# A change to a kernel

A Trainium2 kernel in raw Bass. Each change is traced through the code before it is run; then its result is given, and at the end why.

## The inputs

From the reference program:

~~~python
kernel_name = 'mk_conv_preact_d2_conv_nchw512_6231d8'
~~~

The reference program's inputs, by name, type and shape:

~~~text
x: float32 [16, 512, 32, 32]
L0_conv_q_w: float32 [512, 512]
L0_conv_kv_w: float32 [1024, 512]
L0_conv_dw_w: float32 [512, 1, 3, 3]
L0_conv_dw_b: float32 [512]
L0_conv_bn_gamma: float32 [512]
L0_conv_bn_beta: float32 [512]
L0_conv_bn_mean: float32 [512]
L0_conv_bn_var: float32 [512]
L0_conv_pw_w: float32 [512, 512, 1, 1]
L0_conv_pw_b: float32 [512]
L0_conv_proj_w: float32 [512, 512]
L0_conv_proj_b: float32 [512]
L0_conv_enh1_w: float32 [512, 512]
L0_conv_enh1_b: float32 [512]
L0_conv_enh2_w: float32 [512, 512]
L0_conv_enh2_b: float32 [512]
L1_conv_bias: float32 [512]
L1_conv_up_filter: float32 [12]
L1_conv_down_filter: float32 [12]
~~~

## The kernel

This version passes the check below. Parts that the changes do not touch are left out, as marked.

~~~python
from contextlib import ExitStack
import concourse.bass as bass
from concourse import mybir
F32 = mybir.dt.float32
F32R = mybir.dt.float32r
I32 = mybir.dt.int32
U32 = mybir.dt.uint32
ALU = mybir.AluOpType
ACT = mybir.ActivationFunctionType
AX = mybir.AxisListType
P = 128
B, C, H, W = 16, 512, 32, 32
N = H * W
CT = C // P
NT = N // P
HALF = 512
HEADS, POOL = 8, 7
AG = POOL * POOL
PAIR = 2 * AG
AGS = HEADS * AG
HD = C // HEADS
SCALE = float(HD) ** -0.5
GROUP = C // 32
GN_EPS, BN_EPS = 1e-5, 1e-5
SLOPE, CLAMP, ROOT2 = 0.2, 256.0, 2.0 ** 0.5
# ... lines 26 to 28 left out
MR, MC = 4, 8
PHASES = (2 * H + TAPS - 2) // 2
WH, WW = MR + 5, MC + 5
WIN_N = WH * WW
PT_N = 4 * MR * MC
ROWS, COLS = range(0, PHASES, MR), range(0, PHASES, MC)
PADH = 5 + ROWS[-1] + MR
SPANS = [(max(0, n - 5), max(0, 5 - n), min(W, n + MC) - max(0, n - 5)) for n in COLS]
PATCHES = [(m, n) for m in ROWS for n in COLS]
# ... lines 38 to 45 stand in the diff
NORM_PARTS = 6
COLS_AT = {ROWS_AT + POOL: (0, 1, 2), ROWS_AT + POOL + 1: (3, 4), ROWS_AT + POOL + 2: (5, 6)}
POOL_XT = (3, 5, 7)
# ... lines 49 to 54 left out
Z_AT = {ITEMS * pair + SECTION_PATCHES[z][-1] // 2 + 2: (pair, z) for pair in range(2) for z in range(3)}
Z_LAST = (1, 2)
def z_bank(pair, z, c):
    return 2 * ((3 * pair + z) % 2) + c
def down_part(p):
# ... lines 60 to 62 left out
    return (z, slice(k_lo - first, k_hi - first), slice(l_lo, l_hi),
            slice(k_lo - k0, k_hi - k0), slice(l_lo - l0, l_hi - l0))
def build(nc, x, wq, wk, wvT, pwT, projT, proj, w1T, w2T, dw_w, dw_b, bn_g, bn_b, bn_m, bn_v, pw_b,
          proj_b, enh1_b, enh2_b, bias, up_f, down_f, out, agent_dram, filt_dram):
    with ExitStack() as ctx:
        def sb(name, shape, dt=F32):
            return ctx.enter_context(nc.sbuf_tensor(name, shape, dt))
        def overlay(name, shape):
            with nc.sbuf_tensor(name, shape, F32) as full:
                pass
            return full, sb(name + "_r", shape, F32R)
        def sem(name):
            return ctx.enter_context(nc.semaphore(name))
        w_q, w_k, w_vT, w_projT, w_p1 = [sb(n, [P, CT, C]) for n in ("w_q", "w_k", "w_vT", "w_projT", "w_p1")]
# ... lines 77 to 83 stand in the diff
        par = sb("par", [P, 8, CT])
        tapb = sb("tapb", [P, CT])
        b1p = sb("b1p", [P, CT])
        area = sb("area", [P, POOL, POOL])
        xin = sb("xin", [P, CT, N])
        xn, xn_r = overlay("xn", [P, CT, N])
        x2, x2_r = overlay("x2", [P, CT, N])
        reg_m, reg_m_r = overlay("reg_m", [P, HEADS // 2, C])
# ... lines 92 to 97 left out
        mix_out = prep[0:AG, MIX:MIX + C]
        mix_in = prep[:, MIX + C:MIX + C + CT * AG].rearrange("p (t i j) -> p t i j", i=POOL, j=POOL)
        pwo = prep[:, AGS + 3 * CT * AG:AGS + 4 * CT * AG].rearrange("p (t a) -> p t a", a=AG)
        xwin, reg_f = overlay("xwin", [P, RING, C])
        f_hi = reg_f[0:PAIR]
        reg_a, reg_a_r = overlay("reg_a", [P, NT * C + NT * AGS + 3 * CT * AGS])
        def part(start, *shape, of=reg_a):
            n = 1
            for k in shape:
                n *= k
            names = "abcd"[:len(shape)]
            return of[:, start:start + n].rearrange(f"p ({' '.join(names)}) -> p {' '.join(names)}",
                                                       **dict(zip(names, shape)))
        xT, pT = part(0, NT, C), part(NT * C, NT, AGS)
        pxT = part(NT * (C + AGS), CT, AGS)
        g_k_hi, g_q_hi = [part(NT * (C + AGS) + k * CT * AGS, CT, AGS, of=reg_a_r) for k in (1, 2)]
        g_k_lo = reg_m_r[:].rearrange("p t c -> p (t c)")[:, AGS:AGS + CT * AGS].rearrange("p (t a) -> p t a", t=CT)
        x_ring = [reg_f[:, 0:2], reg_f[:, 2:4], part(NT * (C + AGS), 2, C, of=reg_a_r)]
        BAND_N = PADH * WW
        XPAD = CT * len(COLS) * BAND_N
        xpad_run = part(0, CT, len(COLS), BAND_N)
        xpad = part(0, CT, len(COLS), BAND_N).rearrange("p t n (h w) -> p t n h w", w=WW)
        LOW = 2 * len(COLS) * BAND_N
        f_lo = part(LOW, CT, C, of=reg_a_r)[0:PAIR]
        m_lo = part(LOW + CT * C, CT, C, of=reg_a_r)[0:PAIR]
# ... lines 123 to 128 stand in the diff
        qT_hi = reg_y_r[:, CT * N:2 * CT * N].rearrange("p (n t s) -> p n t s", n=NT, t=4)
        qT_lo = x2_r[:].rearrange("p c (h t s) -> p (c h) t s", h=2, t=4)
        kmax_run, ksum_run = reg_y[:, 0:AGS], reg_y[:, AGS:2 * AGS]
        qp = reg_y[:, 2 * AGS:6 * AGS].rearrange("p (s a) -> p s a", s=4)
        g_q_lo = reg_y_r[:, 6 * AGS:(6 + CT) * AGS].rearrange("p (t a) -> p t a", t=CT)
        YPT = RING * HALF
        rowsum = reg_y[:, YPT:YPT + CT * POOL * W].rearrange("p (t i w) -> p t i w", t=CT, i=POOL)
        CPAD = YPT + CT * POOL * W
# ... lines 137 to 142 stand in the diff
        at_in = reg_y[0:PAIR, ATI:ATI + CT * P].rearrange("p (t d) -> p t d", t=HEADS // 2)
        kmax = sb("kmax", [PAIR, HEADS // 2])
        ones = sb("ones", [P, 1])
        krec = sb("krec", [PAIR, HEADS // 2])
        qmax, qsum = sb("qmax", [P, 2, HEADS]), sb("qsum", [P, 2, HEADS])
        bns = sb("bns", [P, CT, 2, 6])
        stat = sb("stat", [P, CT, 2])
        gs = sb("gs", [P, CT, 2])
        small = sb("small", [P, 8, CT])
        nv, ny, nt1, nt2 = [small[:, k, :] for k in range(4)]
        rstd, shift = [small[:, 4 + k, :] for k in range(2)], [small[:, 6 + k, :] for k in range(2)]
        idle = [sb(f"idle{j}", [P, 8]) for j in range(2)]
        carried = [0, 0]
        fzero = x2[0:2, 1, HALF:HALF + FILT]
        frow = [x2[0:WIN_N, 2, 2 * MR * j:2 * MR * j + 2 * MR] for j in range(2)]
        fcol = [x2[0:WIN_N, 3, 2 * MC * j:2 * MC * j + 2 * MC] for j in range(2)]
        psum = ctx.enter_context(nc.psum_tensor("psum", [P, 8, HALF], F32))
# ... lines 160 to 166 left out
        v_op, v_tap, v_p1, v_b1, v_dn, v_bias = [sem(n) for n in ("v_op", "v_tap", "v_p1", "v_b1", "v_dn", "v_bias")]
# ... lines 168 to 177 left out
        pw_ready, pwo_ready = sem("pw_ready"), sem("pwo_ready")
        at_stored, at_loaded, at_turned, at_ready = sem("at_stored"), sem("at_loaded"), sem("at_turned"), sem("at_ready")
# ... lines 180 to 185 stand in the diff
        sk_made, sT_ready, kmax_run_ready = sem("sk_made"), sem("sT_ready"), sem("kmax_run_ready")
        kmax_turned, kmax_ready, kmax_spread = sem("kmax_turned"), sem("kmax_ready"), sem("kmax_spread")
# ... lines 188 to 200 left out
        win_made, win_ready = sem("win_made"), sem("win_ready")
        up_made, relu_ready, up_read = sem("up_made"), sem("relu_ready"), sem("up_read")
# ... lines 203 to 210 left out
        def row(v):
            return v.rearrange("(a n) -> a n", a=1)
# ... lines 213 to 224 stand in the diff
            return reg_y_r[:, 6 * AGS + HALF * k:6 * AGS + HALF * k + HALF]
        def pT_ring(n, k):
            if n % 4 < 2:
                return part(NT * (C + AGS) + AGS * (2 * (n % 4) + k), AGS, of=reg_a_r)
            return g_k_lo[:, 2 * (n % 4 - 2) + k, :]
        def xT_low_part(eng, n):
            return eng.tensor_tensor(xT_ring(n, 1), xT[:, n, :], xT_ring(n, 0).bitcast(F32), ALU.subtract)
# ... lines 232 to 234 left out
        def _(sp):
            def load_x(i, first=False):
                for t in range(CT):
                    sp.dma_start(xin[:, t, :], x[i].rearrange("(t p) n -> t p n", p=P)[t])\
                        .then_inc(x_first[t] if first else x_loaded, 16)
            def load_pw():
                sp.dma_start(w_pwT, tiles(pwT)).then_inc(pw_load, 16)
            def mix_bounce(i):
                sp.wait_ge(mix_ready, i + 1)
                sp.dma_start(agent_dram[1].rearrange("(a c) -> a c", a=AG), mix_out).then_inc(mix_stored, 16)
                sp.wait_ge(mix_stored, 16 * i + 16)
                sp.dma_start(mix_in.rearrange("p t i j -> p t (i j)"),
                             agent_dram[1].rearrange("(t p a) -> p t a", t=CT, p=P)).then_inc(mix_loaded, 16)
            def agent_bounce(i, first=False):
                sp.wait_ge(pwo_ready, i + 1)
                sp.dma_start(agent_dram[0].rearrange("(t p a) -> p t a", t=CT, p=P), pwo).then_inc(at_stored, 16)
                sp.wait_ge(at_stored, 16 * i + 16)
                if not first:
                    sp.wait_ge(at_turned, i)
                for hh in range(2):
                    src = agent_dram[0].rearrange("(t h i d) -> h i t d", t=HEADS // 2, h=2, i=AG)[hh]
                    sp.dma_start(at_in[AG * hh:AG * hh + AG, :, HD * hh:HD * hh + HD], src).then_inc(at_loaded, 16)
            def store(b, pair, half):
                sp.wait_ge(z_ready, 12 * b + 6 * pair + (4 if half == 0 else 6))
                for c in range(2):
                    t = 2 * pair + c
                    sp.dma_start(out[b].rearrange("(t p) n -> t p n", p=P)[t, :, HALF * half:HALF * half + HALF],
                                 x2[:, t, HALF * half:HALF * half + HALF]).then_inc(x2_moved, 16)
            load_x(0, first=True)
            sp.wait_ge(pool_setup, 1)
            sp.dma_start(m_bias[0:AG, :], row(proj_b).broadcast_to([AG, C])).then_inc(row_load, 16)
            sp.dma_start(x2[0:AG, 0, 0:C], row(enh2_b).broadcast_to([AG, C])).then_inc(x2_moved, 16)
            sp.dma_start(filt_dram, fzero).then_inc(f_store, 16)
            sp.wait_ge(f_store, 16)
            for j, f in enumerate((up_f, down_f)):
                sp.dma_start(filt_dram[j:j + 1, 16:16 + TAPS], row(f)).then_inc(f_store, 16)
            sp.wait_ge(f_store, 48)
            for j in range(2):
                for dst, start, steps in ((frow[j], 10, [[2, WH], [0, WW], [1, 2 * MR]]),
                                          (fcol[j], 2, [[0, WH], [2, WW], [1, 2 * MC]])):
                    sp.dma_start(dst,
                                 bass.AP(tensor=filt_dram.tensor, offset=FILT * j + start, ap=steps)).then_inc(f_load, 16)
            mix_bounce(0)
# ... lines 278 to 291 stand in the diff
                    mix_bounce(b + 1)
                store(b, 1, 0)
# ... lines 294 to 296 left out
            with sp.Fori(0, B - 1, 1) as b:
                image(b, True)
            image(B - 1, False)
            sp.wait_ge(x2_moved, 16 + 16 * 8 * B)
        @block.gpsimd
        def _(pool):
            links = [0]
            def link(ins, base, carried=True):
                links[0] += 1
                ins.then_inc(pchain, 1)
                pool.wait_ge(pchain, base + links[0])
                if not carried:
                    carry(pool, 0)
            pool.memset(ident[:], 0.0)
# ... lines 311 to 316 stand in the diff
            for i, (r0, r1) in enumerate(WIN):
                for par_j in range(2):
# ... lines 319 to 321 left out
            link(pool.affine_select(out=ident[:], in_=ident[:], compare_op=ALU.not_equal, fill=1.0, base=0,
                                    pattern=[[-1, P]], channel_multiplier=1), 0)
# ... lines 324 to 342 stand in the diff
                    ins = pool.tensor_scalar(pooled[:, t], pooled[:, t], rstd[0][:, t:t + 1],
                                             shift[0][:, t:t + 1], ALU.mult, ALU.add)
                ins.then_inc(pn_ready, 1)
                pool.wait_ge(mix_loaded, 16 * i + 16)
                carry(pool, 0)
                link(pool.memset(cpad, 0.0), base, carried=False)
                for t in range(CT):
                    ins = pool.tensor_copy(cpad[:, t, 1:1 + POOL, 1:1 + POOL], mix_in[:, t])
                link(ins, base)
                pool.wait_ge(v_tap, 1)
                for k in range(9):
                    win = cpad[:, :, k // 3:k // 3 + POOL, k % 3:k % 3 + POOL]
                    tap = tapw[:, :, k:k + 1].rearrange("p t (a b) -> p t a b", a=1).broadcast_to([P, CT, POOL, POOL])
                    if k == 0:
                        link(pool.tensor_tensor(conv, win, tap, ALU.mult), base)
                    else:
                        link(pool.tensor_tensor(ctmp, win, tap, ALU.mult), base)
                        link(pool.tensor_tensor(conv, conv, ctmp, ALU.add), base)
                c3 = conv.rearrange("p t i j -> p t (i j)")
                tb = tapb[:].rearrange("p (t o) -> p t o", o=1).broadcast_to([P, CT, AG])
                link(pool.tensor_tensor(c3, c3, tb, ALU.add), base, carried=False)
                pool.tensor_scalar(c3, c3, 0.0, None, ALU.max).then_inc(conv_ready, 1)
            agent_conv(0, 0)
            assert links[0] == PCHAIN_BEFORE, ("PCHAIN_BEFORE", links[0])
            def image(b, ahead):
                links[0] = 0
                base = PCHAIN_BEFORE + PCHAIN_IMAGE * b
                for n in range(NT):
                    pool.wait_ge(qrec_ready, NT * b + n + 1)
                    e = qp[:, n % 4, :].rearrange("p (h a) -> p h a", h=HEADS)
                    r = qsum[:, n % 2, :].rearrange("p (h o) -> p h o", o=1).broadcast_to([P, HEADS, AG])
                    pool.tensor_tensor(e, e, r, ALU.mult).then_inc(qp_ready, 1)
# ... lines 375 to 390 left out
                carry(pool, 0)
                border(0)
                border(1)
                for i in range(8):
                    nh, f = i // 4, i % 4
                    cs = slice(HALF * nh, HALF * nh + HALF)
                    pool.wait_ge(h1_full, 8 * b + i + 1)
# ... lines 398 to 408 stand in the diff
                image(b, True)
            image(B - 1, False)
        @block.scalar
        def _(act):
            def copy(out_, in_, scale=1.0):
                return act.activation(out_, in_, ACT.Copy, scale=scale)
            def norm_x(i, t):
                act.wait_ge(norm_ready, i + 1)
                act.activation(xn[:, t, :], xin[:, t, :], ACT.Identity, scale=rstd[0][:, t:t + 1],
                               bias=shift[0][:, t:t + 1]).then_inc(xn_ready, 1)
            def turn_agents(i):
                act.wait_ge(at_turned, i + 1)
                copy(at_bd, psum[:, 1, 0:AGS].rearrange("p (t a) -> p t a", a=PAIR), SCALE).then_inc(at_ready, 1)
            def g_copy(i, g):
                act.wait_ge(g_made, 8 * i + g + 1)
                copy((g_k_hi if g < CT else g_q_hi)[:, g % CT, :], psum[:, 4 + g % 4, 0:AGS]).then_inc(g_high, 1)
            def x_split(i, n):
# ... lines 426 to 429 left out
                copy(ring(n, 0), xn[:, :, token_tile(n)]).then_inc(x_high, 1)
# ... lines 431 to 433 left out
            for dst, src, loaded in ((pw_in, proj, p1_load), (p1_in, w1T, p1_load), (w_pwT, pwT, pw_load), (w_k[:], wk, kq_load),
                                     (w_q[:], wq, kq_load), (w_vT[:], wvT, v_load), (w_projT[:], projT, proj_load),
                                     (w2_in, w2T, w2_load)):
                act.dma_start(dst, tiles(src)).then_inc(loaded, 16)
# ... lines 438 to 444 left out
            def image(b, ahead):
                def xT_copy(n):
                    act.wait_ge(xT_made, NT * b + n + 1)
                    copy(xT[:, n, :], psum[:, 4, :]).then_inc(xT_ready[0], 1)
                def sT_copy(n):
                    act.wait_ge(sk_made, NT * b + n + 1)
                    copy(pT[:, n, :], psum[:, n % 2, 0:AGS]).then_inc(sT_ready, 1)
# ... lines 452 to 457 left out
                def xT_split(n):
# ... lines 459 to 463 left out
                    copy(xT_ring(n, 0), xT[:, n, :]).then_inc(xT_high, 1)
                def p_split(n):
                    act.wait_ge(kexp_ready, NT * b + n + 1)
                    copy(pT_ring(n, 0), pT[:, n, :]).then_inc(p_high, 1)
                def px_copy(t):
                    act.wait_ge(px_made, 4 * b + t + 1)
                    copy(pxT[:, t, :], psum[:, PX_BANKS[t], 0:AGS]).then_inc(px_ready, 1)
                def qT_copy(n):
                    act.wait_ge(qT_made, NT * b + n + 1)
                    copy(qT_hi[0:PAIR, n], psum[0:PAIR, 6, :].rearrange("p (t n) -> p t n", t=4))\
# ... lines 474 to 500 left out
                for t in range(4):
                    act.wait_ge(f_made, 4 * b + t + 1)
                    copy(f_hi[:, t, :], psum[0:PAIR, 4 + t, :], krec[:, t:t + 1]).then_inc(f_ready, 1)
                for t in range(1, 4):
                    act.wait_ge(m_made, 4 * b + t + 1)
                    copy(m_hi[:, t, :], psum[0:PAIR, t, :], krec[:, t:t + 1]).then_inc(m_high, 1)
                for i in range(8):
                    nh, f = i // 4, i % 4
                    act.wait_ge(h1_made, 8 * b + i + 1)
                    act.activation(h1_hi[:, f, HALF * nh:HALF * nh + HALF], psum[:, (4 + i) % 8, :], ACT.Relu,
                                   bias=b1p[:, f:f + 1]).then_inc(h1_ready, 1)
                def pad(t, n):
                    c0, at, cn = SPANS[n]
                    act.activation(xpad[:, t, n, 5:5 + H, at:at + cn],
                                   x2[:, t, :].rearrange("p (h w) -> p h w", h=H)[:, :, c0:c0 + cn],
                                   ACT.Identity, scale=rstd[1][:, t:t + 1], bias=shift[1][:, t:t + 1])\
                        .then_inc(xpad_ready[0], 1)
                act.wait_ge(norm1_ready, 2 * b + 1)
                for n in range(len(COLS)):
# ... lines 520 to 526 stand in the diff
                        .then_inc(relu_ready, 1)
                win_copy(0)
                win_copy(1)
                relu(0)
                for s in range(STEPS):
                    if s + 2 < STEPS:
                        win_copy(s + 2)
                    if s + 1 < STEPS:
# ... lines 535 to 554 left out
        def _(dve):
            links = [0]
            def link(ins, base, carried=True):
                links[0] += 1
                ins.then_inc(chain, 1)
                dve.wait_ge(chain, base + links[0])
                if not carried:
                    carry(dve, 1)
            def rsqrt(v, y, base, part=None):
                a, c = nt1[:, 0:v.shape[1]], nt2[:, 0:v.shape[1]]
                if part in (None, 0):
                    link(dve.tensor_scalar(a.bitcast(U32), v.bitcast(U32), 1, None, ALU.logical_shift_right), base)
                    link(dve.tensor_scalar(y.bitcast(I32), a.bitcast(I32), -1.0, float(0x5F3759DF), ALU.mult, ALU.add), base)
                    link(dve.tensor_scalar(v, v, -0.5, None, ALU.mult), base)
                for step in range(1, 4):
                    if part in (None, step):
                        link(dve.tensor_tensor(a, y, v, ALU.mult), base)
                        link(dve.tensor_tensor(c, a, y, ALU.mult), base)
                        link(dve.scalar_tensor_tensor(y, c, 1.5, y, ALU.add, ALU.mult), base)
            def bn_stats(src, t, half):
                return dve.bn_stats(bns[:, t, half, :], src[:, t, HALF * half:HALF * half + HALF])
            def channel_stats(tiles_, base, ready):
                for t in tiles_:
                    ins = dve.bn_aggr(stat[:, t, :], bns[:, t])
                ts = slice(tiles_[0], tiles_[-1] + 1)
                link(ins, base)
                link(dve.tensor_tensor(nt1[:, 0:len(tiles_)], stat[:, ts, 0], stat[:, ts, 0], ALU.mult), base)
                dve.tensor_tensor(stat[:, ts, 1], stat[:, ts, 1], nt1[:, 0:len(tiles_)], ALU.add).then_inc(ready, 1)
            def group_norm(made, i, bank, which, tiles_, base, ready, part=None):
                n = len(tiles_)
                ts = slice(tiles_[0], tiles_[-1] + 1)
                if part in (None, 0):
                    dve.wait_ge(made, i + 1)
                    dve.tensor_copy(gs[:, ts, :].rearrange("p t s -> p (t s)"), psum[:, bank, 0:2 * n])\
# ... lines 589 to 591 left out
                    link(dve.scalar_tensor_tensor(nv[:, 0:n], gs[:, ts, 1], GN_EPS, nt1[:, 0:n], ALU.add, ALU.subtract), base)
                if part is None:
                    rsqrt(nv[:, 0:n], rstd[which][:, ts], base)
                elif 1 <= part <= 4:
                    rsqrt(nv[:, 0:n], rstd[which][:, ts], base, part - 1)
                if part in (None, NORM_PARTS - 1):
                    dve.scalar_tensor_tensor(shift[which][:, ts], gs[:, ts, 0], -1.0, rstd[which][:, ts], ALU.mult, ALU.mult)\
                        .then_inc(ready, 1)
            def pool_rows(i_img, i):
                r0, r1 = WIN[i]
                src = xin[:].rearrange("p t (h w) -> p t w h", h=H)[:, :, :, r0:r1]
                return dve.tensor_reduce(rowsum[:, :, i, :], src, AX.X, ALU.add)
# ... lines 604 to 607 left out
            def mix_copy(i, bank):
                dve.wait_ge(mix_made, i + 1)
                dve.tensor_copy(mix_out, psum[0:AG, bank, :]).then_inc(mix_ready, 1)
            def pwo_copy(i, bank, first=False):
# ... lines 612 to 614 left out
                dve.tensor_tensor(pwo, psum[:, bank, 0:CT * AG].rearrange("p (t a) -> p t a", t=CT),
                                  par[:, 5, :].rearrange("p (t o) -> p t o", o=1).broadcast_to([P, CT, AG]), ALU.add)\
                    .then_inc(pwo_ready, 1)
            def x_rest(i, n):
                dve.wait_ge(x_high, NT * i + n + 1)
                dve.tensor_tensor(ring(n, 1), xn[:, :, token_tile(n)], ring(n, 0).bitcast(F32), ALU.subtract)\
                    .then_inc(x_low, 1)
            def g_rest(i, g):
                dve.wait_ge(g_high, 8 * i + g + 1)
                hi, lo = (g_k_hi, g_k_lo) if g < CT else (g_q_hi, g_q_lo)
                dve.tensor_tensor(lo[:, g % CT, :], psum[:, 4 + g % 4, 0:AGS], hi[:, g % CT, :].bitcast(F32), ALU.subtract)\
# ... lines 626 to 643 left out
            link(dve.tensor_tensor(ny, ny, par[:, 1, :], ALU.mult), 0)
            link(dve.tensor_tensor(nt1, par[:, 0, :], par[:, 3, :], ALU.subtract), 0)
            link(dve.tensor_tensor(nt1, nt1, ny, ALU.mult), 0)
            link(dve.tensor_tensor(tapb[:], nt1, par[:, 2, :], ALU.add), 0)
            dve.tensor_tensor(tapw[:], tapw[:], ny.rearrange("p (t o) -> p t o", o=1).broadcast_to([P, CT, 9]),
                              ALU.mult).then_inc(v_tap, 1)
            mix_copy(0, 7)
            for t in range(CT):
                dve.wait_ge(pe_p1, t + 1)
                dve.tensor_copy(w_p1[:, t, :], psum[:, t, :]).then_inc(v_p1, 1)
# ... lines 654 to 665 stand in the diff
            pwo_copy(0, 5, first=True)
            dve.wait_ge(pe_dn, 1)
            dve.tensor_copy(op_dn[:].rearrange("p a b -> p (a b)"), psum[:, 6, 0:WIN_N]).then_inc(v_dn, 1)
            dve.wait_ge(w2_load, 16)
            link(dve.tensor_copy(flat(w_2T_hl[:, 0]), flat(w2_in)), 0)
            dve.tensor_tensor(flat(w_2T_hl[:, 1]), flat(w2_in), flat(w_2T_hl[:, 0]).bitcast(F32), ALU.subtract).then_inc(w_split, 1)
# ... lines 672 to 675 left out
            assert links[0] == CHAIN_BEFORE, ("CHAIN_BEFORE", links[0])
            def image(b, ahead):
                links[0] = 0
                base = CHAIN_BEFORE + CHAIN_IMAGE * b
# ... lines 680 to 690 left out
                def k_sub(n):
                    if n == 0:
                        dve.wait_ge(kmax_spread, b + 1)
                    dve.tensor_tensor(pT[:, n, :], pT[:, n, :], psum[:, 1, 0:AGS], ALU.subtract).then_inc(ksub_ready, 1)
# ... lines 695 to 697 left out
                def q_sub(n):
# ... lines 699 to 701 left out
                    dve.tensor_tensor(qp[:, n % 4, :].rearrange("p (h a) -> p h a", h=HEADS), s,
                                      qmax[:, n % 2, :].rearrange("p (h o) -> p h o", o=1).broadcast_to([P, HEADS, AG]),
                                      ALU.subtract).then_inc(qsub_ready, 1)
# ... lines 705 to 711 left out
                def qT_rest(n):
                    hi, src = qT_hi[0:PAIR, n], psum[0:PAIR, 6 + n % 2, :].rearrange("p (t n) -> p t n", t=4)
                    if n % 2:
                        dve.wait_ge(qT_made, NT * b + n + 1)
                        dve.tensor_copy(hi, src).then_inc(qT_ready[1], 1)
                    dve.wait_ge(qT_ready[n % 2], 4 * b + n // 2 + 1)
                    dve.tensor_tensor(qT_lo[0:PAIR, n], src, hi.bitcast(F32), ALU.subtract).then_inc(qT_low, 1)
# ... lines 719 to 765 left out
                for hh in range(2):
                    r, c = slice(HD * hh, HD * hh + HD), slice(AG * hh, AG * hh + AG)
# ... lines 768 to 772 left out
                def rest(low, high, src, t, ready, n):
                    dve.wait_ge(ready, n)
                    return dve.scalar_tensor_tensor(low[:, t, :], src, krec[:, t:t + 1], high[:, t, :].bitcast(F32),
                                                    ALU.mult, ALU.subtract)
# ... lines 777 to 779 left out
                link(dve.scalar_tensor_tensor(m_tmp, psum[0:PAIR, 0, :], krec[:, 0:1], m_bias[:], ALU.mult, ALU.add), base)
                link(dve.tensor_copy(m_hi[:, 0, :], m_tmp), base)
                link(dve.tensor_tensor(m_lo[:, 0, :], m_tmp, m_hi[:, 0, :].bitcast(F32), ALU.subtract), base, carried=False)
# ... lines 783 to 792 left out
                def pad(t, n):
                    c0, at, cn = SPANS[n]
                    dve.tensor_scalar(xpad[:, t, n, 5:5 + H, at:at + cn],
                                      x2[:, t, :].rearrange("p (h w) -> p h w", h=H)[:, :, c0:c0 + cn],
                                      rstd[1][:, t:t + 1], shift[1][:, t:t + 1], ALU.mult, ALU.add)\
                        .then_inc(xpad_ready[1], 1)
                for i in range(NT):
                    t, cs = i // 2, slice(HALF * (i % 2), HALF * (i % 2) + HALF)
                    dve.wait_ge(o_made, NT * b + i + 1)
                    dve.tensor_tensor(x2[:, t, cs], psum[:, (4 + i) % 8, :], xin[:, t, cs], ALU.add).then_inc(x2_ready, 1)
                    if i:
                        dve.wait_ge(x2_ready, NT * b + i)
                        ins = bn_stats(x2, (i - 1) // 2, (i - 1) % 2)
# ... lines 806 to 814 left out
                link(bn_stats(x2, CT - 1, 1), base, carried=False)
                channel_stats(range(2, CT), base, stat1_ready)
                def leaky(s):
# ... lines 818 to 823 stand in the diff
                    dve.tensor_scalar(y, y, CLAMP / ROOT2, -CLAMP / ROOT2, ALU.min, ALU.max).then_inc(y_ready, 1)
                def z_add(pair, z):
                    dve.wait_ge(z_made, 6 * b + 3 * pair + z + 1)
                    if z:
                        dve.wait_ge(z_ready, 12 * b + 6 * pair + 2 * z)
                    r0, r1 = SECTION_ROWS[z]
                    for c in range(2):
# ... lines 831 to 836 stand in the diff
                        z_add(*Z_AT[s])
                    if 0 <= s - NORM1_AT < NORM_PARTS:
                        group_norm(gstat1_ready, 2 * b + 1, 3, 1, range(2, CT), base, norm1_ready, s - NORM1_AT)
# ... lines 840 to 868 left out
                if ahead:
# ... lines 870 to 873 left out
                    assert links[0] == CHAIN_IMAGE, ("CHAIN_IMAGE", links[0])
# ... lines 875 to 878 left out
        def _(pe):
            def mm(out_, lhsT, rhs, start, stop, **kw):
                return pe.matmul(out_, lhsT, rhs, start=start, stop=stop, **kw)
            def mm3(out_, a_hi, a_lo, b_hi, b_lo, first, last):
                mm(out_, a_hi, b_lo, first, False)
                mm(out_, a_lo, b_hi, False, False)
                return mm(out_, a_hi, b_hi, False, last)
            def group_stats(i, bank, tiles_, ready, made):
                pe.wait_ge(ready, i + 1)
                ts = slice(tiles_[0], tiles_[-1] + 1)
                mm(psum[:, bank, 0:2 * len(tiles_)], gmean[:], stat[:, ts, :].rearrange("p t s -> p (t s)"), True, True)\
                    .then_inc(made, 1)
            def mix(i, bank):
                pe.wait_ge(pn_ready, i + 1)
                for t in range(CT):
                    ins = mm(psum[0:AG, bank, P * t:P * t + P], pooled[:, t].rearrange("p i j -> p (i j)"), ident[:],
                             True, True)
                ins.then_inc(mix_made, 1)
            def pointwise(i, bank):
                pe.wait_ge(pw_load, 16 * (i + 1))
                pe.wait_ge(conv_ready, i + 1)
                for o in range(CT):
                    for k in range(CT):
                        ins = mm(psum[:, bank, AG * o:AG * o + AG], w_pwT[:, k, P * o:P * o + P],
                                 conv[:, k].rearrange("p i j -> p (i j)"), k == 0, k == CT - 1)
                ins.then_inc(pw_ready, 1)
            def turn_agents(i):
                pe.wait_ge(at_loaded, 32 * (i + 1))
                for t in range(HEADS // 2):
                    ins = pe.transpose(psum[:, 1, PAIR * t:PAIR * t + PAIR], at_in[:, t, :], ident[0:PAIR, 0:PAIR])
                ins.then_inc(at_turned, 1)
            def fold_agents(i, prior):
                pe.wait_ge(at_ready, i + 1)
                for g in range(8):
                    prior(g)
                    w = w_k if g < CT else w_q
                    for t in range(HEADS // 2):
                        ins = mm(psum[:, 4 + g % 4, PAIR * t:PAIR * t + PAIR], w[:, t, P * (g % CT):P * (g % CT) + P],
# ... lines 917 to 922 left out
            for m in range(CT):
                for k in range(CT):
                    ins = mm(psum[:, m, :], pw_in[:, k, P * m:P * m + P], p1_in[:, k, :], k == 0, k == CT - 1)
                ins.then_inc(pe_p1, 1)
            pe.wait_ge(par_load, 16 * 9)
            for m in range(CT):
                for k in range(CT):
                    ins = mm(psum[:, 6, m:m + 1], p1_in[:, k, P * m:P * m + P], par[:, 7, k:k + 1], k == 0, k == CT - 1)
# ... lines 931 to 933 left out
            pe.wait_ge(v_op, 1)
            pe.transpose(psum[:, 6, 0:WIN_N], x2[0:WIN_N, 1, 0:PT_N], ident[0:WIN_N, 0:WIN_N]).then_inc(pe_dn, 1)
# ... lines 936 to 946 left out
                if g >= 4:
                    pe.wait_ge(g_low, g - 3)
# ... lines 949 to 954 stand in the diff
                def k_scores(n):
                    if n >= 2:
                        pe.wait_ge(sT_ready, NT * b + n - 1)
                    pe.wait_ge(x_low, NT * b + n + 1)
                    for k in range(CT):
                        ins = mm3(psum[:, n % 2, 0:AGS], ring(n, 0)[:, k, :], ring(n, 1)[:, k, :],
                                  g_k_hi[:, k, :], g_k_lo[:, k, :], k == 0, k == CT - 1)
                    ins.then_inc(sk_made, 1)
                def turn_max():
                    pe.wait_ge(kmax_run_ready, b + 1)
                    for t in range(4):
                        ins = pe.transpose(psum[0:PAIR, 0, P * t:P * t + P], kmax_run[:, PAIR * t:PAIR * t + PAIR], ident[:])
                    ins.then_inc(kmax_turned, 1)
                def spread_max():
                    pe.wait_ge(kmax_ready, b + 1)
                    for t in range(4):
                        ins = mm(psum[:, 1, PAIR * t:PAIR * t + PAIR], kmax[:, t:t + 1].broadcast_to([PAIR, P]),
                                 ident[0:PAIR, 0:PAIR], True, True)
                    ins.then_inc(kmax_spread, 1)
                def turn_x(n):
# ... lines 975 to 978 left out
                    for k in range(CT):
                        ins = pe.transpose(psum[:, 4 + n % 2, P * k:P * k + P], xn[:, k, token_tile(n)], ident[:])
                    ins.then_inc(xT_made, 1)
                def q_scores(n):
# ... lines 983 to 986 left out
                    for k in range(CT):
                        ins = mm3(psum[:, 2 + n % 2, 0:AGS], ring(n, 0)[:, k, :], ring(n, 1)[:, k, :],
                                  g_q_hi[:, k, :], g_q_lo[:, k, :], k == 0, k == CT - 1)
                    ins.then_inc(sq_made, 1)
                def aggregate_x(n):
# ... lines 992 to 1000 left out
                    for t in range(CT):
                        ts = slice(P * t, P * t + P)
                        ins = mm3(psum[:, PX_BANKS[t], 0:AGS], xT_ring(n, 0)[:, ts], xT_ring(n, 1)[:, ts],
# ... lines 1004 to 1008 left out
                def turn_q(n):
# ... lines 1010 to 1012 left out
                    for t in range(4):
                        ins = pe.transpose(psum[0:PAIR, 6 + n % 2, P * t:P * t + P],
                                           qp[:, n % 4, PAIR * t:PAIR * t + PAIR], ident[:])
# ... lines 1016 to 1034 left out
                for t in range(4):
                    for k in range(CT):
                        ins = mm(psum[:, 0, PAIR * t:PAIR * t + PAIR], w_vT[:, k, P * t:P * t + P],
# ... lines 1038 to 1040 left out
                for t in range(4):
                    ins = mm(psum[0:PAIR, 1, t:t + 1], ksum_run[:, PAIR * t:PAIR * t + PAIR], ones[:], True, True)
                ins.then_inc(ksum_made, 1)
                pe.wait_ge(agg_ready, b + 1)
                for t in range(4):
# ... lines 1046 to 1049 left out
                    mm(psum[0:PAIR, 4 + t, :], agg[:, t, :], w_p1[:, t, :], True, True).then_inc(f_made, 1)
                for t in range(4):
# ... lines 1052 to 1055 left out
                    mm(psum[0:PAIR, t, :], agg[:, t, :], w_projT[:, t, :], True, True).then_inc(m_made, 1)
                for i in range(8):
# ... lines 1058 to 1065 left out
                    ns, fs = slice(4 * nh, 4 * nh + 4), slice(P * f, P * f + P)
                    for t in range(4):
                        ins = mm3(psum[:, (4 + i) % 8, :], f_hi[:, t, fs], f_lo[:, t, fs],
                                  qT_hi[0:PAIR, ns, t, :], qT_lo[0:PAIR, ns, t, :], t == 0, t == 3)
                    ins.then_inc(h1_made, 1)
                for i in range(NT):
# ... lines 1072 to 1074 left out
                    bank = psum[:, (4 + i) % 8, :]
                    for t in range(4):
                        mm3(bank, qT_hi[0:PAIR, i, t, :], qT_lo[0:PAIR, i, t, :], m_hi[:, t, :], m_lo[:, t, :], t == 0, False)
                    for k in range(CT):
                        ts = slice(P * i, P * i + P)
                        ins = mm3(bank, h1_hi[:, k, ts], h1_lo[:, k, ts], w_2T_hl[:, 0, k, :], w_2T_hl[:, 1, k, :],
                                  False, k == CT - 1)
                    ins.then_inc(o_made, 1)
                    if i == 5:
                        pe.wait_ge(x2_ready, NT * b + 4)
                        group_stats(2 * b, 7, range(2), stat1_ready, gstat1_ready)
# ... lines 1086 to 1091 stand in the diff
                        for c in range(2):
                            at = P * (2 * j + c)
                            ins = pe.transpose(psum[0:WIN_N, 4 + s % 2, at:at + P],
                                               xpad_run[:, 2 * pair + c, n // MC, WW * m:WW * (m + WH)], ident[:])
                    ins.then_inc(win_made, 1)
                def up(s):
# ... lines 1098 to 1105 stand in the diff
                    for j in range(2):
                        p = 2 * item + j
                        z, ks, ls, ws, wl = down_part(p)
                        first, last = p == SECTION_PATCHES[z][0], p == SECTION_PATCHES[z][-1]
                        if first and 3 * pair + z >= 2:
                            pe.wait_ge(z_ready, 12 * b + 2 * (3 * pair + z) - 2)
                        if first and (pair, z) == (0, 1):
                            pe.wait_ge(gs_read[1], 2 * b + 2)
                        if first and (pair, z) == (1, 0) and ahead:
                            pe.wait_ge(gs_read[0], b + 2)
                        if first and (pair, z) == (1, 1) and ahead:
                            pe.wait_ge(mix_ready, b + 2)
                        for c in range(2):
                            out_ = psum[:, z_bank(pair, z, c), :].rearrange("p (k l) -> p k l", l=W)[:, ks, ls]
                            at = P * (2 * j + c)
                            ins = mm(out_, ypt[:, s % RING, at:at + P], op_dn[:, ws, wl], first, last, skip_group_check=True)
                        if last:
                            ins.then_inc(z_made, 1)
                pe.wait_ge(border_ready, CT * b + 2)
                for j in range(2):
# ... lines 1126 to 1132 stand in the diff
                        pe.wait_ge(x2_ready, NT * b + NT)
                    if s + 2 == ITEMS:
                        pe.wait_ge(border_ready, CT * (b + 1))
                        for j in range(2):
                            pe.wait_ge(xpad_ready[j], 2 * len(COLS) * (b + 1))
                    if s + 2 < STEPS:
                        cut(s + 2)
                    if s + 1 < STEPS:
# ... lines 1141 to 1155 left out
                        pointwise(b + 1, 0)
                    if s == TURN_AT:
                        turn_agents(b + 1)
# ... lines 1159 to 1165 stand in the diff
                            pe.wait_ge(g_low, 8 * (b + 1) + g - 3)
                    fold_agents(b + 1, prior)
# ... lines 1168 to 1170 left out
def kernel(**inputs):
# ... lines 1172 to 1177 left out
    arrays = {
        "x": a("x").reshape(B, C, N),
        "wq": a("L0_conv_q_w"), "wk": kv[:C], "wvT": kv[C:].T,
        "pwT": a("L0_conv_pw_w").reshape(C, C).T,
        "projT": a("L0_conv_proj_w").T, "proj": a("L0_conv_proj_w"),
        "w1T": a("L0_conv_enh1_w").T, "w2T": a("L0_conv_enh2_w").T,
        "dw_w": a("L0_conv_dw_w").reshape(C, 9), "dw_b": a("L0_conv_dw_b"),
# ... lines 1185 to 1188 left out
        "bias": a("L1_conv_bias"), "up_f": a("L1_conv_up_filter")[::-1], "down_f": a("L1_conv_down_filter"),
# ... lines 1190 to 1193 left out
    out = nc.dram_tensor("out", (B, C, N), F32, kind="ExternalOutput").ap()
    agent_dram = nc.dram_tensor("agent_scratch", (2, C * AG), F32, kind="Internal").ap()
# ... lines 1196 to 1198 left out
    return got.reshape(B, C, H, W)
~~~

## The check

Each version is built for the chip and then run in the instruction-level simulator with its race detector on. The run must end, and the outputs must be finite and agree with the reference within bounds. A version can fail by a data race, a semaphore race, a deadlock, NaN or inf, wrong values, a read of memory that it has not written, or a refusal by the build. The simulator fills memory that was never written with NaN and refuses most reads of bytes that still belong to an earlier tile. The race detector takes semaphore waits and drains, with what follows from them, as order. Queue order serves between TensorE's matmuls and transposes, except in the row-tile case below; on another engine it does not order a compute instruction's write after an earlier compute instruction's read, whatever the distance. It also counts as data races, when nothing orders them, two engines on one PSUM bank and 32-partition quadrant, reads included; two matmuls from different row tiles of one tiling mode into one bank and quadrant; and two Pool instructions in which different Q7 cores both read or both write the same 16 partitions, the cores being counted from each operand's start partition. A wait on an engine's compute instruction covers its earlier compute instructions. Most reads of SBUF or PSUM bytes last written under another tensor's name are refused, padding included.

## Change 1, to the kernel above

~~~diff
--- before.py
+++ after.py
@@ -38,8 +38,8 @@
 ITEMS = len(PATCHES) // 2
 STEPS = 2 * ITEMS
 RING = 4
-CHAIN_BEFORE, CHAIN_IMAGE = 36, 77
-PCHAIN_BEFORE, PCHAIN_IMAGE = 24, 27
+CHAIN_BEFORE, CHAIN_IMAGE = 37, 77
+PCHAIN_BEFORE, PCHAIN_IMAGE = 24, 30
 STAT1_AT, NORM1_AT, PAD1_AT = 1, 2, 8
 BN_AT, ROWS_AT, STAT_AT, NORM_AT, XN_AT = 4, 12, 17, 18, 24
 MIX_AT, PW_AT, TURN_AT = 27, 42, 47
@@ -77,7 +77,8 @@
         w_2T_hl = sb("w_2T_hl", [P, 2, CT, C], F32R)
         ident = sb("ident", [P, P])
         gmean = sb("gmean", [P, P])
-        op_up = sb("op_up", [WIN_N + 2, 2, PT_N])
+        op_up = sb("op_up", [WIN_N + 1, PT_N])
+        op_up_hl = sb("op_up_hl", [WIN_N + 2, 2, PT_N], F32R)
         op_dn = sb("op_dn", [PT_N, WH, WW])
         m_bias = sb("m_bias", [PAIR, C])
         tapw = sb("tapw", [P, CT, 9])
@@ -123,6 +124,7 @@
         m_tmp = part(LOW + 2 * CT * C, C)[0:PAIR]
         h1_tmp = part(LOW + 2 * CT * C, 2, HALF)
         pw_in, p1_in, w2_in = [part(k * CT * C, CT, C) for k in range(3)]
+        op_in = part(3 * CT * C, PT_N)[0:WIN_N + 2]
         reg_y, reg_y_r = overlay("reg_y", [P, 2 * CT * N])
         h1_hi = reg_y_r[:, 0:CT * N].rearrange("p (t n) -> p t n", t=CT)
         h1_lo = xn_r
@@ -137,6 +139,9 @@
         cpad = reg_y[:, CPAD:CPAD + CT * (POOL + 2) ** 2].rearrange("p (t i j) -> p t i j", t=CT, i=POOL + 2)
         PWT = CPAD + CT * (POOL + 2) ** 2
         w_pwT = reg_y[:, PWT:PWT + CT * C].rearrange("p (t n) -> p t n", t=CT)
+        BIAS_ROWS = slice(96, WIN_N + 2)
+        BIAS = PWT + CT * C + CT * P
+        bias_in = reg_y[:, BIAS:BIAS + 2 * P]
         ypt = reg_y[:, 0:RING * HALF].rearrange("p (s c) -> p s c", c=HALF)
         agg = sb("agg", [P, HEADS // 2, PAIR])
         ATI = PWT + CT * C
@@ -180,6 +185,9 @@
         g_made = sem("g_made")
         g_high, g_low = sem("g_high"), sem("g_low")
         x_high, x_low = sem("x_high"), sem("x_low")
+        op_split, bias_place, bias2_load = sem("op_split"), sem("bias_place"), sem("bias2_load")
+        bias_high, bias_low = sem("bias_high"), sem("bias_low")
+        win_low = sem("win_low")
         xT_high, p_high, p_low, px_step = sem("xT_high"), sem("p_high"), sem("p_low"), sem("px_step")
         xT_low = [sem("xT_low_dve"), sem("xT_low_pool")]
         bias_load = sem("bias_load")
@@ -213,12 +221,14 @@
         def token_tile(nt):
             start = 2 * P * (nt // 2) + nt % 2
             return slice(start, start + 2 * P - 1, 2)
-        def carry(eng, mine):
+        def carry(eng, mine, rows=slice(0, P)):
             k = carried[mine] % 8
             carried[mine] += 1
-            eng.tensor_tensor(idle[mine][:, k:k + 1], ident[:, 0:1], ident[:, 1:2], ALU.mult)
+            return eng.tensor_tensor(idle[mine][rows, k:k + 1], ident[rows, 0:1], ident[rows, 1:2], ALU.mult)
         def ring(n, k):
             return x_ring[n % 3][:, k, :].rearrange("p (t s) -> p t s", t=CT)
+        def xwin_hi(s):
+            return reg_f[0:WIN_N, s % 2, :]
         def xT_ring(n, k):
             if n % 3 < 2:
                 return reg_f[:, 2 * (n % 3) + k, :]
@@ -278,14 +288,14 @@
             agent_bounce(0, first=True)
             def image(b, ahead):
                 sp.wait_ge(px_made, CT * (b + 1))
-                for pair in range(2):
-                    sp.dma_start(xwin[WIN_N + pair:WIN_N + pair + 1].rearrange("p k (j c) -> p (k j) c", j=2),
-                                 bass.AP(tensor=bias.tensor, offset=2 * P * pair, ap=[[0, 2 * RING], [1, 2 * P]]))\
-                        .then_inc(bias_load, 16)
+                sp.dma_start(xwin[WIN_N:WIN_N + 1].rearrange("p k (j c) -> p (k j) c", j=2),
+                             bass.AP(tensor=bias.tensor, offset=0, ap=[[0, 2 * RING], [1, 2 * P]])).then_inc(bias_load, 16)
                 if ahead:
                     sp.wait_ge(x2_ready, 8 * b + 8)
                     load_x(b + 1)
                     load_pw()
+                sp.wait_ge(bias_place, b + 1)
+                sp.dma_start(bias_in[WIN_N + 1:WIN_N + 2, :], row(bias[2 * P:4 * P])).then_inc(bias2_load, 16)
                 store(b, 0, 0)
                 store(b, 0, 1)
                 if ahead:
@@ -311,6 +321,7 @@
             pool.memset(gmean[:], 1.0 / GROUP)
             pool.memset(ones[:], 1.0)
             pool.memset(op_up[:], 1.0)
+            pool.memset(op_in, 1.0)
             for t in (m_bias, agg):
                 pool.memset(t[:], 0.0)
             link(pool.memset(fzero, 0.0), 0)
@@ -324,19 +335,19 @@
             gv = gmean[:].rearrange("p (g c) -> p g c", c=GROUP)
             link(pool.affine_select(out=gv, in_=gv, compare_op=ALU.is_ge, fill=0.0, base=0,
                                     pattern=[[-GROUP, P // GROUP], [0, GROUP]], channel_multiplier=1), 0)
-            pool.affine_select(out=op_up[:, 0], in_=op_up[:, 0], compare_op=ALU.is_ge, fill=0.0, base=WIN_N,
-                               pattern=[[0, PT_N]], channel_multiplier=-1)
-            pool.affine_select(out=op_up[:, 1], in_=op_up[:, 1], compare_op=ALU.is_ge, fill=0.0, base=-WIN_N - 1,
+            pool.affine_select(out=op_in, in_=op_in, compare_op=ALU.is_ge, fill=0.0, base=-WIN_N - 1,
                                pattern=[[0, PT_N]], channel_multiplier=1)
             pool.affine_select(out=gv, in_=gv, compare_op=ALU.is_ge, fill=0.0, base=GROUP - 1,
                                pattern=[[GROUP, P // GROUP], [0, GROUP]], channel_multiplier=-1).then_inc(pool_setup, 1)
-            def agent_conv(i, base):
+            def agent_conv(i, base, between=None):
                 pool.wait_ge(pool_ready, i + 1)
                 carry(pool, 0)
                 pool.memset(at_in, 0.0)
                 link(pool.tensor_tensor(pooled.rearrange("p t i j -> p t (i j)"), pooled.rearrange("p t i j -> p t (i j)"),
                                         area[:].rearrange("p i j -> p (i j)").rearrange("p (o n) -> p o n", o=1)
                                         .broadcast_to([P, CT, AG]), ALU.mult), base)
+                if between:
+                    between()
                 pool.wait_ge(norm_ready, i + 1)
                 carry(pool, 0)
                 for t in range(CT):
@@ -398,11 +409,30 @@
                     pool.tensor_tensor(h1_lo[:, f, cs], h1_tmp[:, i % 2, :], h1_hi[:, f, cs].bitcast(F32), ALU.subtract)\
                         .then_inc(h1_low, 1)
                 pool.wait_ge(x2_ready, NT * b + NT)
+                link(carry(pool, 0), base)
+                carry(pool, 0, BIAS_ROWS)
+                pool.memset(bias_in[BIAS_ROWS], 0.0).then_inc(bias_place, 1)
+                pool.wait_ge(bias_place, b + 1)
                 carry(pool, 0)
                 border(2)
                 border(3)
+                def bias_rows():
+                    pool.wait_ge(bias2_load, 16 * (b + 1))
+                    carry(pool, 0)
+                    src = bias_in[BIAS_ROWS].rearrange("p (o c) -> p o c", o=1).broadcast_to([WIN_N + 2 - 96, 2, 2 * P])
+                    for k, s_ in ((0, ITEMS), (1, ITEMS + 1)):
+                        hi, lo = [reg_f[BIAS_ROWS, 2 * h + s_ % 2, :].rearrange("p (j c) -> p j c", j=2) for h in range(2)]
+                        pool.wait_ge(up_made, STEPS * b + s_ - 1)
+                        link(carry(pool, 0), base)
+                        carry(pool, 0, BIAS_ROWS)
+                        pool.tensor_copy(hi, src).then_inc(bias_high, 1)
+                        pool.wait_ge(bias_high, 2 * b + k + 1)
+                        pool.tensor_tensor(lo, src, hi.bitcast(F32), ALU.subtract).then_inc(bias_low, 1)
+                        pool.wait_ge(bias_low, 2 * b + k + 1)
                 if ahead:
-                    agent_conv(b + 1, base)
+                    agent_conv(b + 1, base, bias_rows)
+                else:
+                    bias_rows()
                 if ahead:
                     assert links[0] == PCHAIN_IMAGE, ("PCHAIN_IMAGE", links[0])
             with pool.Fori(0, B - 1, 1) as b:
@@ -520,7 +550,10 @@
                     pad(0, n)
                 def win_copy(s):
                     act.wait_ge(win_made, STEPS * b + s + 1)
-                    copy(xwin[0:WIN_N, s % RING, :], psum[0:WIN_N, 4 + s % 2, :]).then_inc(win_ready, 1)
+                    dst = xwin[0:WIN_N, s % RING, :] if s < ITEMS else xwin_hi(s)
+                    if ITEMS <= s < ITEMS + 2:
+                        act.wait_ge(bias_high, 2 * b + s - ITEMS + 1)
+                    copy(dst, psum[0:WIN_N, 4 + s % 2, :]).then_inc(win_ready, 1)
                 def relu(s):
                     act.wait_ge(up_made, STEPS * b + s + 1)
                     act.activation(ypt[:, s % RING, :], psum[:, 6 + s % 2, :], ACT.Relu, scale=1.0 - SLOPE)\
@@ -654,12 +687,15 @@
             dve.wait_ge(pe_b1, 1)
             dve.tensor_tensor(b1p[:], psum[:, 6, 0:CT], par[:, 6, :], ALU.add).then_inc(v_b1, 1)
             dve.wait_ge(f_load, 16 * 4)
-            for j, dst, gain in ((0, op_up[0:WIN_N, 0], 4.0), (0, op_up[0:WIN_N, 1], 4.0), (1, x2[0:WIN_N, 1, 0:PT_N], ROOT2)):
+            for j, dst, gain in ((0, op_up[0:WIN_N], 4.0), (0, op_in[0:WIN_N], 4.0), (1, x2[0:WIN_N, 1, 0:PT_N], ROOT2)):
                 ins = dve.scalar_tensor_tensor(
                     dst.rearrange("p (r s) -> p r s", r=2 * MR),
                     frow[j].rearrange("p (r o) -> p r o", o=1).broadcast_to([WIN_N, 2 * MR, 2 * MC]), gain,
                     fcol[j].rearrange("p (o s) -> p o s", o=1).broadcast_to([WIN_N, 2 * MR, 2 * MC]), ALU.mult, ALU.mult)
             ins.then_inc(v_op, 1)
+            dve.wait_ge(v_op, 1)
+            link(dve.tensor_copy(op_up_hl[:, 0], op_in), 0)
+            dve.tensor_tensor(op_up_hl[:, 1], op_in, op_up_hl[:, 0].bitcast(F32), ALU.subtract).then_inc(op_split, 1)
             dve.wait_ge(row_load, 16)
             dve.wait_ge(x2_moved, 16)
             dve.tensor_tensor(m_bias[0:AG, :], m_bias[0:AG, :], x2[0:AG, 0, 0:C], ALU.add).then_inc(v_bias, 1)
@@ -818,6 +854,12 @@
                     dve.wait_ge(relu_ready, STEPS * b + s + 1)
                     y = ypt[:, s % RING, :]
                     dve.scalar_tensor_tensor(y, psum[:, 6 + s % 2, :], SLOPE, y, ALU.mult, ALU.add).then_inc(up_read, 1)
+                def win_rest(s):
+                    dve.wait_ge(win_ready, STEPS * b + s + 1)
+                    if s < ITEMS + 2:
+                        dve.wait_ge(bias_low, 2 * b + s - ITEMS + 1)
+                    dve.tensor_tensor(reg_f[0:WIN_N, 2 + s % 2, :], psum[0:WIN_N, 4 + s % 2, :],
+                                      xwin_hi(s).bitcast(F32), ALU.subtract).then_inc(win_low, 1)
                 def clamp(s):
                     dve.wait_ge(up_read, STEPS * b + s + 1)
                     y = ypt[:, s % RING, :]
@@ -831,6 +873,8 @@
                         xs = x2[:, 2 * pair + c, W * r0:W * r1]
                         dve.tensor_tensor(xs, psum[:, z_bank(pair, z, c), 0:W * (r1 - r0)], xs, ALU.add).then_inc(z_ready, 1)
                 for s in range(STEPS):
+                    if ITEMS <= s + 2 < STEPS:
+                        win_rest(s + 2)
                     leaky(s)
                     clamp(s)
                     if s in Z_AT:
@@ -949,6 +993,7 @@
             fold_agents(0, first_prior)
             pe.wait_ge(v_bias, 1)
             pe.wait_ge(w_split, 1)
+            pe.wait_ge(op_split, 1)
             pe.wait_ge(v_load, 16)
             pe.wait_ge(proj_load, 16)
             def image(b, ahead):
@@ -1086,6 +1131,8 @@
                 def cut(s):
                     if s >= 2:
                         pe.wait_ge(win_ready, STEPS * b + s - 1)
+                    if s - 2 >= ITEMS:
+                        pe.wait_ge(win_low, ITEMS * b + s - 1 - ITEMS)
                     pair, item = s // ITEMS, s % ITEMS
                     for j in range(2):
                         m, n = PATCHES[2 * item + j]
@@ -1098,8 +1145,14 @@
                     pe.wait_ge(win_ready, STEPS * b + s + 1)
                     if s >= 2:
                         pe.wait_ge(up_read, STEPS * b + s - 1)
-                    rows, pair = slice(0, WIN_N + 2), s // ITEMS
-                    mm(psum[:, 6 + s % 2, :], op_up[:, pair, :], xwin[rows, s % RING, :], True, True).then_inc(up_made, 1)
+                    rows, bank = slice(0, WIN_N + 2), psum[:, 6 + s % 2, :]
+                    if s < ITEMS:
+                        ins = mm(bank, op_up[:], xwin[0:WIN_N + 1, s % RING, :], True, True)
+                    else:
+                        pe.wait_ge(win_low, ITEMS * b + s + 1 - ITEMS)
+                        ins = mm3(bank, op_up_hl[:, 0, :], op_up_hl[:, 1, :], reg_f[rows, s % 2, :], reg_f[rows, 2 + s % 2, :],
+                                  True, True)
+                    ins.then_inc(up_made, 1)
                 def down(s):
                     pe.wait_ge(y_ready, STEPS * b + s + 1)
                     pair, item = s // ITEMS, s % ITEMS
@@ -1126,7 +1179,7 @@
                     pe.wait_ge(xpad_ready[j], 2 * len(COLS) * b + len(COLS))
                 cut(0)
                 cut(1)
-                pe.wait_ge(bias_load, 32 * (b + 1))
+                pe.wait_ge(bias_load, 16 * (b + 1))
                 up(0)
                 for s in range(STEPS + 1):
                     if s == 0:
@@ -1159,7 +1212,7 @@
                 if ahead:
                     def prior(g):
                         if g < 2:
-                            pe.wait_ge(win_ready, STEPS * (b + 1))
+                            pe.wait_ge(win_low, ITEMS * (b + 1))
                         elif g < 4:
                             pe.wait_ge(up_read, STEPS * (b + 1))
                         else:
~~~

### Trace

1. The hunks, in order.
- Constants: CHAIN_BEFORE becomes 37, PCHAIN_IMAGE 30.
- SBUF: `op_up` becomes [118, 128] F32, and `op_up_hl` [119, 2, 128] F32R is new (WIN_N = 9 * 13 = 117).
- Views: `op_in` in reg_a, `bias_in` in reg_y, `BIAS_ROWS` = 96..118.
- Semaphores: op_split, bias_place, bias2_load, bias_high, bias_low, win_low.
- `carry` takes rows and returns its instruction; `xwin_hi(s)` is reg_f[0:117, s%2].
- SP: one bias row into xwin partition 117, and a second bias load into bias_in row 118.
- Pool setup: memset and select on `op_in`. `agent_conv` gets a `between` callback.
- Pool image: bias_in memset, then `bias_rows` writing reg_f rows 96..118, high and low.
- ACT: `win_copy` goes to xwin_hi from s = ITEMS on.
- DVE: split of op_in at setup, and `win_rest` per second-half step.
- PE: op_split wait, win_low waits in `cut` and `up`, mm3 in `up`, bias_load target 16, and `prior` on win_low.

2. Counts. DVE setup adds one `link`: 36 + 1 = 37. Pool image adds `link(carry(pool, 0), base)` once before the memset and once per trip of the two-trip loop: 27 + 3 = 30. Both constants agree. In setup one affine_select replaces two unlinked ones, so 24 stays.

3. op_in. It starts at 3 * 2048 = 6144 with 128 columns, inside reg_a (4096 + 3136 + 4704 = 11936), and beyond the three staging areas that end at 6144. The memset of 1 is followed by linked Pool instructions. The select with base -118 and multiplier 1 keeps partitions p >= 118, so row 117 is 0 and row 118 is 1. DVE then writes rows 0..116, waits v_op, and reads 0..118. The exact order of Pool setup before DVE rests on a DVE wait that is left out; pool_setup is signalled by the last select. PE waits `op_split` before the images, so pT's later use of those bytes comes after through sk_made. The values fit: second-half steps take bias from row 118, and row 117 contributes zero.

4. bias_in. PWT = 2048 + 896 + 324 = 3268, so BIAS = 3268 + 2048 + 512 = 5828, ending at 6084, inside 8192. It overlaps qT_hi (4096..8191). Pool waits `x2_ready, NT * b + NT` before the memset, which follows o_made, so PE's reads of qT_hi are done. The DMA to row 118 waits bias_place, and Pool waits bias2_load before reading. Rows 96..117 come from the memset under name reg_y, and row 118 from the DMA under reg_y. All bytes are written under the name read. The w_pwT load ends at 5316, so there is no overlap.

5. Ring slots at the changeover. Hidden TAPS fixes ITEMS; COLS and ROWS at 12 taps give PHASES 37, 10 * 5 = 50 patches, ITEMS 25, STEPS 50. Steps 21, 22, 23, 24 use slots 1, 2, 3, 0. Step 25 uses high slot 1 and low slot 3; step 26 uses 0 and 2. Pool waits `up_made, STEPS * b + s_ - 1`: 24 for s_ = 25, so up(0..23) are complete, covering slots 1 and 3. For s_ = 26 it waits 25, covering up(24) on slot 0 and up(22) on slot 2. Earlier readers are cleared.

6. Is there a cycle? ACT at s = 23 issues win_copy(25), which needs bias_high 1, hence up(23). PE issued up(23) at s = 22, before cut(25). DVE at s = 23 runs win_rest(25), needing win_ready 26 and bias_low 1; neither needs leaky(23). Then PE up(25) at s = 24 needs win_low 1. For 26, bias_high 2 needs up(24), issued at PE s = 23. Pool reaches bias_rows after pool_ready, whose rows are at s near 12..18, before 23. No cycle appears.

7. Steady state, s = 27. cut(27) writes bank 5 and waits win_ready 26 and win_low 1, so both readers of step 25 are done. win_copy(27) overwrites slot 1 rows 0..116. Its win_made wait covers up(25), earlier on PE, and through cut's win_low wait it covers win_rest(25). win_rest(27) overwrites slot 3 after win_ready 28, which carries the same order. Last: win_rest(49) at DVE s = 47 gives 25 per image, and `up(49)` waits 25b + 25. ACT and DVE on banks 4 and 5: win_rest(s) waits win_ready(s), and adjacent steps use different banks. Closed.

8. Who else touches the high slot while it is being filled? Pool runs
`pool.tensor_copy(hi, src).then_inc(bias_high, 1)`, then
`pool.wait_ge(bias_high, 2 * b + k + 1)`, then
`pool.tensor_tensor(lo, src, hi.bitcast(F32), ALU.subtract).then_inc(bias_low, 1)`.
With k = 0, s_ = 25, `hi` is reg_f[96:119, 1, :], so the subtract reads partitions 96..118 of slot 1. ACT's win_copy(25) does `act.wait_ge(bias_high, 2 * b + s - ITEMS + 1)`, which is 2b + 1, and writes xwin_hi(25) = reg_f[0:117, 1, :]. The shared bytes are partitions 96..116, all 512 columns.

9. Does anything order that Pool read before the ACT write? ACT waits win_made 50b + 26, from PE cut(25). That cut waits win_ready 50b + 24 and has no bias_low or win_low wait, since s - 2 = 23 is below ITEMS. Pool's bias_high fires on the copy, before the subtract starts. The only waits on bias_low are Pool's own and DVE's in win_rest(25). That DVE instruction comes after win_ready 26, that is after the ACT write. No path runs from the subtract's completion to win_copy(25). The same holds for k = 1: win_copy(26) waits bias_high 2b + 2, and the subtract reading slot 0 rows 96..116 follows that increment.

10. Does the value matter? The low rows 96..116 are later overwritten by win_rest, which does wait bias_low, and rows 117 and 118 are not touched by ACT. Results would stay right, yet the two accesses to one memory remain unordered.

11. Other operands. Pool accesses only SBUF, starting at partition 96. `win_rest` has one PSUM input and one SBUF input, both from partition 0. mm3 takes 119 partitions of F32R on both sides, N = 512, one bank. First-half matmuls read xwin rows 0..117, written under xwin by ACT and the DMA. Second-half reads are under reg_f, written by ACT, Pool and DVE. Nothing illegal shows.

12. Weighing. Slot reuse, counts, names and the wait graph close. The unordered pair of step 9 does not depend on the schedule: ACT waits on the copy's semaphore while the following Pool subtract still reads those partitions. It is met in the first image at step 25, before any output comparison. The forecast is a data race.

Verdict before the run: it fails with a data race (chance of passing: 5 in 100).

### Result

The version failed with a data race.

~~~text
RaceCondition: Single-core race (core 0)
READ(xwin_r) without proper synchronization with prior op WRITE(xwin_r) which is Activation instruction #165, but this READ is only synchronized with Activation instructions through #161.
Prior Instruction I-1089 : ACT Activation wait:S[bias_high]>=R[Activation_tmp_919] out=[dt.float32r@xwin_r_set+512:[[2048, 117], [1, 512]]] in=[dt.float32@psum_set+2560:[[4096, 117], [1, 512]], 0, 1, 0] func=ActivationFunctionType.Copy  update:S[win_ready]++1
Current Instruction I-451 :  PL TensorTensor wait:S[bias_high]>=R[Pool_tmp_448] out=[dt.float32r@xwin_r_set+198144:[[2048, 23], [1, 512]]] in=[dt.float32@reg_y_set+792260:[[8192, 23], [0, 2], [1, 256]], dt.float32@xwin_r_set+197120:[[2048, 23], [1, 512]]] op=AluOpType.subtract  update:S[bias_low]++1
~~~

## Trying a fix

Step 9 found this fault. The READ is Pool's subtract I-451, 23 partitions of `hi`; the WRITE is I-1089, `win_copy` into 117 partitions, waiting only on `bias_high`. Both sit at column 512, slot 1. ACT must wait for the subtract's own `bias_low`; the same line serves slot 0.

~~~diff
--- before.py
+++ after.py
@@ -553,5 +553,5 @@
                     dst = xwin[0:WIN_N, s % RING, :] if s < ITEMS else xwin_hi(s)
                     if ITEMS <= s < ITEMS + 2:
-                        act.wait_ge(bias_high, 2 * b + s - ITEMS + 1)
+                        act.wait_ge(bias_low, 2 * b + s - ITEMS + 1)
                     copy(dst, psum[0:WIN_N, 4 + s % 2, :]).then_inc(win_ready, 1)
                 def relu(s):
~~~

Each `bias_low` increment ends the subtract that reads `hi`, and the wait also covers the earlier copy, so both changeover slots are ordered. The subtract needs only `up_made` through step 23 or 24, never the new `win_copy`, so no cycle forms. Each later `bias_low` increment follows Pool's wait on the one before, and no link count or space total changes. The remaining risk is a second fault in left-out lines, or wrong values, that the early stop hid. Chance of passing: 80 in 100.

The patched version passed the check.

The pass confirms the order for both changeover steps; the patched version was not run on a chip. The patch cures the fault and gives up the overlap of `win_copy` with Pool's subtract there. The printed code shows no other place to mend. The cause's "waiting only on `bias_high`" is false: `act.wait_ge(win_made, STEPS * b + s + 1)` comes first, though it does not cover the subtract. The try's "needs only `up_made`" is false too: Pool also waits on `bias2_load` and `bias_high` before the subtract, and on `pool_ready` where `agent_conv` calls `bias_rows`. By the printed lines the first two do not depend on the new `win_copy`; the signal of `pool_ready` is left out, and the pass shows that no deadlock arises.

## Why change 1 failed

The check's rule decides: a read and a later write on different engines need a semaphore path. Before the change `win_copy` wrote partitions 0 to 116, and the bias DMAs filled 117 and 118, so Pool had no part in filling the window rows.

By the code, only the checker objects: `win_rest` rewrites low partitions 96 to 116 after `bias_low` and before PE's `win_low` wait; 117 and 118 stay right. This was not run on a chip.

The trace in hindsight. The forecast was right. Steps 8 and 9 decided it, and step 10's account of the values agrees with the code.

Step 11 is false in "Pool accesses only SBUF, starting at partition 96": `pool.memset(op_in, 1.0)` and each default `carry(pool, 0)` start at partition 0. The verdict does not use it.

Step 9 is false where it names only Pool's waits and `win_rest(25)` as waits on `bias_low`: `win_rest(26)` waits on it too. That wait comes after `win_ready` of its own step, so it does not order `win_copy` either.

Step 3's order of Pool setup before DVE rests on a left-out wait. Step 5 takes 12 taps, with TAPS left out, and step 6's "near 12..18" names only the row sums before `pool_ready`: `COLS_AT` puts three more steps at 19 to 21, still before 23, and the lines that use it are left out. The patched version's pass shows that those doubts, and the cycle question, hid no failure that the simulator finds.

To carry over. When a scratch operand is written by one instruction, read by the next on the same engine, and then partly overwritten by another engine, check that waits order the overwrite after the last reader, and not only after the writer.
